# A change to a kernel

A Trainium2 kernel in Tile for eight cores. Each change is traced through the code before it is run; then its result is given, and at the end why.

## The inputs

From the reference program:

~~~python
kernel_name = 'mk_prb_d2_jaxref_r8_2aea45'
~~~

The reference program's inputs, by name, type and shape, before any split over the cores:

~~~text
L0_attn_qkv: bfloat16 [8, 256, 256]
L0_attn_in_proj: bfloat16 [768, 256]
L0_attn_in_proj_bias: bfloat16 [768]
L0_attn_out_w: bfloat16 [256, 256]
L0_attn_out_b: bfloat16 [256]
L0_attn_alibi_slopes: bfloat16 [16]
L0_ffn_Wg: bfloat16 [8, 256, 256]
L0_ffn_Wu: bfloat16 [8, 256, 256]
L0_ffn_Wd: bfloat16 [8, 256, 256]
L0_ffn_Wr: bfloat16 [256, 8]
L0_ffn_temperature: bfloat16 [1]
L1_attn_Wq: bfloat16 [16, 256, 16]
L1_attn_bq: bfloat16 [16, 16]
L1_attn_Wk: bfloat16 [16, 256, 16]
L1_attn_bk: bfloat16 [16, 16]
L1_attn_Wv: bfloat16 [16, 256, 16]
L1_attn_bv: bfloat16 [16, 16]
L1_attn_Wo: bfloat16 [256, 256]
L1_attn_bo: bfloat16 [256]
L1_ffn_W1: bfloat16 [1024, 256]
L1_ffn_b1: bfloat16 [1024]
L1_ffn_W2: bfloat16 [256, 1024]
L1_ffn_b2: bfloat16 [256]
~~~

## The kernel

This version passes the check below.

~~~python
import math
import concourse.tile as tile
from concourse import mybir
from concourse.kernels.custom_comms.mesh import tile_mesh_allgather_device
F32 = mybir.dt.float32
BF = mybir.dt.bfloat16
OP = mybir.AluOpType
AF = mybir.ActivationFunctionType
AX = mybir.AxisListType
GROUPS = [list(range(8))]
ALL = ("core_a", "core_b", "hbm")
NEG = -30000.0
GC = 1.0 / math.e
GL = 0.5 - math.log(4.0 / 3.0)
GU = 0.5
def input_shard_spec():
    return {
        "L0_attn_qkv": (ALL, None, None),
        "L1_ffn_W1": (ALL, None),
        "L1_ffn_W2": (None, ALL),
    }
USE_MAX = False
def kernel(tc, ins, outs):
    nc = tc.nc
    out = outs[0]
    ins = {k: v[tuple(slice(None) for _ in v.shape)] for k, v in ins.items()}
    V, S, G, PE, SP = nc.vector, nc.scalar, nc.gpsimd, nc.tensor, nc.sync
    with (
        tc.sbuf_pool(name="const", bufs=1) as cp,
        tc.sbuf_pool(name="work", bufs=1) as wp,
        tc.sbuf_pool(name="roll", bufs=3) as rp,
        tc.psum_pool(name="ps_sc", bufs=3) as psc,
        tc.psum_pool(name="ps_mm", bufs=1) as pmm,
        tc.psum_pool(name="ps_acc", bufs=1) as pacc,
        nc.allow_low_precision(reason="bf16 operands"),
        nc.allow_non_contiguous_dma(reason="small strided loads"),
    ):
        def mm(shape, dt=F32, name="mmt"):
            return pmm.tile(shape, dt, tag="mm", name=name)
        def sc(name="sct"):
            return psc.tile([128, 2, 512], F32, tag="sc", name=name)
        NOSYNC = mybir.DependencyInfo(mybir.DependencyClass.NoSync, mybir.DependencyReason.DATA)
        last_in = {}
        def after(inst, prev):
            tc.add_manual_dep(inst.ins, prev.ins.name, NOSYNC, reason="order")
        def chain(key, inst):
            if key in last_in:
                after(inst, last_in[key])
            last_in[key] = inst
            return inst
        keep = []
        def mul(t, o, lhsT, rhs, start):
            keep.append(t)
            return chain(id(t), PE.matmul(o, lhsT, rhs, start=start, stop=True, skip_group_check=True))
        def tr(t, o, src, idn):
            keep.append(t)
            return chain(id(t), PE.transpose(o, src, idn))
        S.preload_act_table(AF.Exp)
        x = cp.tile([128, 2, 256], BF, name="x")
        SP.dma_start(out=x[:], in_=ins["L0_attn_qkv"][0].rearrange("(t p) d -> p t d", p=128))
        inp = cp.tile([128, 6, 256], BF, name="inp")
        S.dma_start(out=inp[:], in_=ins["L0_attn_in_proj"].rearrange("(t p) d -> p t d", p=128))
        aug0 = cp.tile([128, 1024], BF, name="aug0")
        aug1 = cp.tile([128, 1024], BF, name="aug1")
        rows = cp.tile([128, 1024], BF, name="rows")
        V.memset(aug0[:], 0.0)
        V.memset(rows[:], 0.0)
        G.memset(aug1[:], 0.0)
        bias = ins["L0_attn_in_proj_bias"]
        hv = lambda a: a.rearrange("o (h j) -> o h j", j=32)
        slp = cp.tile([1, 16], BF, name="slp")
        SP.dma_start(out=slp[:], in_=ins["L0_attn_alibi_slopes"].unsqueeze(0))
        SP.dma_start(out=hv(aug0[0:1, :])[:, :, 0:16], in_=bias[0:512].unsqueeze(0).rearrange("o (h j) -> o h j", j=16))
        SP.dma_start(out=rows[0:1, 0:256], in_=bias[512:768].unsqueeze(0))
        wr = cp.tile([128, 2, 8], BF, name="wr")
        SP.dma_start(out=wr[:], in_=ins["L0_ffn_Wr"].rearrange("(c p) e -> p c e", p=128))
        temp = cp.tile([128, 1], BF, name="temp")
        SP.dma_start(out=temp[:], in_=ins["L0_ffn_temperature"].unsqueeze(0).to_broadcast([128, 1]))
        outw = cp.tile([128, 2, 256], BF, name="outw")
        S.dma_start(out=outw[:], in_=ins["L0_attn_out_w"].rearrange("(t p) d -> p t d", p=128))
        w1s = cp.tile([128, 256], BF, name="w1s")
        w2s = cp.tile([128, 2, 128], BF, name="w2s")
        wg, wu, wd = [], [], []
        for e2 in range(4):
            for lst, nm in ((wg, "Wg"), (wu, "Wu"), (wd, "Wd")):
                t = cp.tile([128, 2, 2, 256], BF, name=f"{nm}{e2}")
                SP.dma_start(out=t[:], in_=ins["L0_ffn_" + nm][2 * e2:2 * e2 + 2].rearrange("e (c p) f -> p e c f", p=128))
                lst += [t[:, 0], t[:, 1]]
            if e2 == 0:
                SP.dma_start(out=w1s[:], in_=ins["L1_ffn_W1"][:, :])
                SP.dma_start(out=w2s[:], in_=ins["L1_ffn_W2"].rearrange("(c p) h -> p c h", p=128))
                SP.dma_start(out=rows[0:1, 256:512], in_=ins["L0_attn_out_b"].unsqueeze(0))
        ident = cp.tile([128, 128], BF, name="ident")
        identf = cp.tile([128, 128], F32, name="identf")
        mhalf = cp.tile([128, 2], F32, name="mhalf")
        V.memset(identf[:], 0.0)
        G.memset(mhalf[:], -0.5)
        G.affine_select(out=identf[:], in_=identf[:], compare_op=OP.not_equal, fill=1.0, base=0, pattern=[[-1, 128]], channel_multiplier=1)
        V.tensor_copy(out=ident[:], in_=identf[:])
        onesm = cp.tile([128, 128], BF, name="onesm")
        V.memset(onesm[:], 1.0)
        onesf = cp.tile([128, 128], F32, name="onesf")
        V.memset(onesf[:], 1.0)
        posf = cp.tile([1, 256], F32, name="posf")
        G.iota(posf[:], pattern=[[1, 256]], base=0, channel_multiplier=0, allow_small_or_imprecise_dtypes=True)
        augr = cp.tile([128, 256], BF, name="augr")
        V.memset(augr[:], 0.0)
        V.memset(augr[0:1, :], 1.0)
        V.tensor_copy(out=augr[32:33, :], in_=posf[:])
        maskn = cp.tile([128, 128], BF, name="maskn")
        V.memset(maskn[:], 0.0)
        G.affine_select(out=maskn[:], in_=maskn[:], compare_op=OP.is_ge, fill=NEG, base=0, pattern=[[-1, 128]], channel_multiplier=1)
        ar = lambda t, p, n, j: hv(t[p:p + 1, n:n + 512])[:, :, j]
        V.tensor_scalar(out=ar(aug0, 0, 0, 16), in0=slp[:], scalar1=4.0, scalar2=None, op0=OP.mult)
        V.memset(ar(aug0, 32, 0, 18), 4.0)
        V.memset(ar(aug0, 32, 512, 16), 1.0)
        V.memset(ar(aug0, 0, 512, 17), 1.0)
        V.tensor_scalar(out=ar(aug0, 0, 512, 18), in0=slp[:], scalar1=-1.0, scalar2=None, op0=OP.mult)
        def layernorm(src, hi, full=None):
            st = wp.tile([128, 2, 6], F32, name="lnst")
            mv = wp.tile([128, 2, 2], F32, name="lnmv")
            rs = wp.tile([128, 2], F32, name="lnrs")
            for t in range(2):
                V.bn_stats(out=st[:, t, :], in_=src[:, t, :])
                V.bn_aggr(out=mv[:, t, :], in_=st[:, t, :])
            V.tensor_scalar(out=rs[:], in0=mv[:, :, 1], scalar1=1e-5, scalar2=None, op0=OP.add)
            G.tensor_tensor(out=rs[:], in0=rs[:], in1=mhalf[:], op=OP.pow)
            for dst in (hi, full):
                if dst is not None:
                    for t in range(2):
                        V.tensor_scalar(out=dst[:, t, :], in0=src[:, t, :], scalar1=mv[:, t, 0:1], scalar2=rs[:, t:t + 1], op0=OP.subtract, op1=OP.mult)
        def transposed(src, nm):
            dst = wp.tile([128, 2, 256], BF, name=nm)
            ps = mm([128, 2, 256], BF)
            for c in range(2):
                for t in range(2):
                    tr(ps, ps[:, c, t * 128:(t + 1) * 128], src[:, t, c * 128:(c + 1) * 128], ident[:])
            V.tensor_copy(out=dst[:], in_=ps[:])
            return dst
        def project_bias(aug, vrow):
            tiles = []
            for k in range(2):
                ps = sc()
                for g in range(4):
                    mul(ps, ps[:, g // 2, (g % 2) * 256:(g % 2 + 1) * 256], aug[:, k * 512 + g * 128:k * 512 + (g + 1) * 128], augr[:], start=(g % 2 == 0))
                tiles.append(ps)
            pv = sc()
            for t in range(2):
                mul(pv, pv[:, t, 0:256], augr[:, 0:128], rows[:, vrow:vrow + 256], start=True)
            return tiles, pv
        def project(pre, wq, wk, wv, xnT):
            tiles, pv = pre
            res = []
            for k, (w, nm, s) in enumerate(((wq, "q", 0.25), (wk, "k", 1.0))):
                dst = wp.tile([128, 4, 256], BF, name=f"{nm}T")
                ps = tiles[k]
                for g in range(4):
                    for c in range(2):
                        mul(ps, ps[:, g // 2, (g % 2) * 256:(g % 2 + 1) * 256], w[:, c, g * 128:(g + 1) * 128], xnT[:, c, :], start=False)
                S.activation(out=dst[:, 0:2, :].rearrange("p g q -> p (g q)"), in_=ps[:, 0, :], func=AF.Copy, scale=s)
                V.tensor_scalar(out=dst[:, 2:4, :].rearrange("p g q -> p (g q)"), in0=ps[:, 1, :], scalar1=s, scalar2=None, op0=OP.mult)
                res.append(dst)
            vaug = wp.tile([128, 2, 16, 17], BF, name="vaug")
            G.memset(vaug[:, :, :, 16], 1.0)
            for t in range(2):
                for c in range(2):
                    mul(pv, pv[:, t, 0:256], xnT[:, c, t * 128:(t + 1) * 128], wv[:, c, :], start=False)
            S.activation(out=vaug[:, :, :, 0:16], in_=pv[:, :, 0:256].rearrange("p t (h j) -> p t h j", j=16), func=AF.Copy)
            return res[0], res[1], vaug
        def subtract_max(qT, kT):
            mpad = wp.tile([128, 2, 4, 4, 32], BF, name="mpad")
            G.memset(mpad[:], 0.0)
            for sp in range(2):
                ps = sc()
                for i in range(2):
                    mul(ps, ps[:, i, :], ident[:], maskn[:].unsqueeze(1).to_broadcast([128, 4, 128]), start=True)
                for g in range(4):
                    for i in range(2):
                        s = sp * 2 + i
                        mul(ps, ps[:, i, g * 128:(g + 1) * 128], qT[32 * s:32 * s + 32, g, 0:128], kT[32 * s:32 * s + 32, g, 0:128], start=False)
                V.tensor_reduce(out=mpad[:, 0, :, sp * 2:sp * 2 + 2, 17].rearrange("p g s -> p s g"), in_=ps[:].rearrange("p i (g k) -> p i g k", g=4), axis=AX.X, op=OP.max, negate=True)
            for sp in range(2):
                for gp in range(2):
                    ps = sc()
                    for i in range(2):
                        mul(ps, ps[:, i, :].rearrange("p (g k) -> p g k", g=2)[:, :, 128:256], ident[:], maskn[:].unsqueeze(1).to_broadcast([128, 2, 128]), start=True)
                    for gl in range(2):
                        for i in range(2):
                            s, g = sp * 2 + i, gp * 2 + gl
                            mul(ps, ps[:, i, gl * 256:(gl + 1) * 256], qT[32 * s:32 * s + 32, g, 128:256], kT[32 * s:32 * s + 32, g, :], start=False)
                    V.tensor_reduce(out=mpad[:, 1, gp * 2:gp * 2 + 2, sp * 2:sp * 2 + 2, 17].rearrange("p g s -> p s g"), in_=ps[:].rearrange("p i (g k) -> p i g k", g=2), axis=AX.X, op=OP.max, negate=True)
            mT = mm([128, 4, 256], BF)
            for qt in range(2):
                for g in range(4):
                    tr(mT, mT[:, g, qt * 128:(qt + 1) * 128], mpad[:, qt, g, :, :].rearrange("p s j -> p (s j)"), ident[:])
            V.tensor_tensor(out=qT[:], in0=qT[:], in1=mT[:], op=OP.add)
        def attention(qT, kT, vaug, floor, exp_after=None):
            P0 = wp.tile([128, 2, 2, 2, 2, 256], BF, name="P0")
            P1 = wp.tile([128, 2, 2, 4, 128], BF, name="P1")
            lastexp = None
            def ex(o, i):
                nonlocal lastexp
                lastexp = S.activation(out=o, in_=i, func=AF.Exp)
                if exp_after is not None:
                    after(lastexp, exp_after)
            for sp in range(2):
                ps = sc()
                for g in range(4):
                    for i in range(2):
                        s = sp * 2 + i
                        mul(ps, ps[:, i, g * 128:(g + 1) * 128], kT[32 * s:32 * s + 32, g, 128:256], qT[32 * s:32 * s + 32, g, 128:256], start=True)
                ex(P1[:, sp].rearrange("p i g q -> p i (g q)"), ps[:])
                d1 = P1[:, sp].rearrange("p i g q -> p (i g) q")
                G.affine_select(out=d1, in_=d1, compare_op=OP.is_ge, fill=0.0, base=0, pattern=[[0, 8], [1, 128]], channel_multiplier=-1)
                for gp in range(2):
                    ps = sc()
                    for gl in range(2):
                        for i in range(2):
                            s, g = sp * 2 + i, gp * 2 + gl
                            mul(ps, ps[:, i, gl * 256:(gl + 1) * 256], kT[32 * s:32 * s + 32, g, 0:128], qT[32 * s:32 * s + 32, g, :], start=True)
                    ex(P0[:, sp, gp].rearrange("p i g q -> p i (g q)"), ps[:])
                    dg = P0[:, sp, gp, :, :, 0:128].rearrange("p i g q -> p (i g) q")
                    G.affine_select(out=dg, in_=dg, compare_op=OP.is_ge, fill=0.0, base=0, pattern=[[0, 4], [1, 128]], channel_multiplier=-1)
                if floor:
                    for gp in range(2):
                        ps = sc()
                        for i in range(2):
                            mul(ps, ps[:, i, :], onesm[:], P0[:, sp, gp, i].rearrange("p g q -> p (g q)"), start=True)
                            mul(ps, ps[:, i, :].rearrange("p (g q) -> p g q", g=2)[:, :, 128:256], onesm[:], P1[:, sp, i, gp * 2:gp * 2 + 2, :], start=False)
                        p0 = P0[:, sp, gp].rearrange("p i g q -> p i (g q)")
                        V.scalar_tensor_tensor(out=p0, in0=ps[:], scalar=1e-10, in1=p0, op0=OP.mult, op1=OP.max)
                        for i in range(2):
                            p1 = P1[:, sp, i, gp * 2:gp * 2 + 2, :]
                            V.scalar_tensor_tensor(out=p1, in0=ps[:, i, :].rearrange("p (g q) -> p g q", g=2)[:, :, 128:256], scalar=1e-10, in1=p1, op0=OP.mult, op1=OP.max)
            att = wp.tile([128, 2, 256], BF, name="att")
            if floor:
                cs = wp.tile([128, 256], F32, name="cs")
                ps = mm([128, 256])
                mul(ps, ps[:].rearrange("p (h j) -> p h j", j=16), onesm[:], vaug[:, 1, :, 0:16], start=True)
                S.activation(out=cs[:], in_=ps[:], func=AF.Copy, scale=1e-10)
            pv = sc()
            pvv = pv[:, :, 0:272].rearrange("p t (h j) -> p t h j", j=17)
            for qt in range(2):
                for h in range(16):
                    g, s = divmod(h, 4)
                    sp, i = divmod(s, 2)
                    gp, gl = divmod(g, 2)
                    mul(pv, pvv[:, qt, h, :], P0[:, sp, gp, i, gl, qt * 128:(qt + 1) * 128], vaug[:, 0, h, :], start=True)
                    if qt == 1:
                        mul(pv, pvv[:, qt, h, :], P1[:, sp, i, g, :], vaug[:, 1, h, :], start=False)
            ri = wp.tile([128, 2, 16], F32, name="ri")
            V.reciprocal(out=ri[:], in_=pvv[:, :, :, 16])
            for qt in range(2):
                rb = ri[:, qt, :].unsqueeze(2).to_broadcast([128, 16, 16])
                if floor and qt == 0:
                    af = wp.tile([128, 16, 16], F32, name="af")
                    V.tensor_tensor(out=af[:], in0=pvv[:, qt, :, 0:16], in1=rb, op=OP.mult)
                    V.tensor_tensor(out=att[:, qt, :], in0=af[:].rearrange("p h j -> p (h j)"), in1=cs[:], op=OP.add)
                else:
                    V.tensor_tensor(out=att[:, qt, :].rearrange("p (h j) -> p h j", j=16), in0=pvv[:, qt, :, 0:16], in1=rb, op=OP.mult)
            return att, lastexp
        xh = wp.tile([128, 2, 256], BF, name="xh")
        xn = wp.tile([128, 2, 256], F32, name="xn0")
        layernorm(x, xh, xn)
        xnT = transposed(xh, "xnT0")
        pre0 = project_bias(aug0, 0)
        wq0 = cp.tile([128, 2, 512], BF, name="wq0")
        wk0 = cp.tile([128, 2, 512], BF, name="wk0")
        wv0 = cp.tile([128, 2, 256], BF, name="wv0")
        ow0 = cp.tile([128, 2, 256], BF, name="ow0")
        G.memset(wq0[:], 0.0)
        G.memset(wk0[:], 0.0)
        def flip(k, dst):
            ps = mm([128, 2, 256], BF)
            for c in range(2):
                for j in range(2):
                    src = outw[:, j, c * 128:(c + 1) * 128] if k == 3 else inp[:, 2 * k + j, c * 128:(c + 1) * 128]
                    tr(ps, ps[:, c, j * 128:(j + 1) * 128], src, ident[:])
            if k < 2:
                S.activation(out=dst[:].rearrange("p c (h j) -> p c h j", j=32)[:, :, :, 0:16], in_=ps[:].rearrange("p c (h j) -> p c h j", j=16), func=AF.Copy)
            else:
                S.activation(out=dst[:], in_=ps[:], func=AF.Copy)
        for k, dst in enumerate((wq0, wk0, wv0)):
            flip(k, dst)
        qT, kT, vaug = project(pre0, wq0, wk0, wv0, xnT)
        xl = wp.tile([128, 2, 256], BF, name="xl")
        V.tensor_tensor(out=xl[:], in0=xn[:], in1=xh[:], op=OP.subtract)
        xlT = transposed(xl, "xlT")
        lg = mm([128, 2, 8])
        for t in range(2):
            n = 0
            for src in (xnT, xlT):
                for c in range(2):
                    mul(lg, lg[:, t, :], src[:, c, t * 128:(t + 1) * 128], wr[:, c, :], start=(n == 0))
                    n += 1
        T8 = lambda nm, n=8: wp.tile([128, 2, n], F32, name=nm)
        sct = wp.tile([128, 1], F32, name="sctmp")
        V.reciprocal(out=sct[:], in_=temp[:])
        V.tensor_scalar(out=sct[:], in0=sct[:], scalar1=0.5, scalar2=None, op0=OP.mult)
        inh = T8("inh")
        S.activation(out=inh[:], in_=lg[:], func=AF.Tanh, scale=sct[:])
        V.tensor_scalar(out=inh[:], in0=inh[:], scalar1=0.5, scalar2=0.5, op0=OP.mult, op1=OP.add)
        zone, dist = T8("zone"), T8("dist")
        V.tensor_scalar(out=dist[:], in0=inh[:], scalar1=-GC, scalar2=None, op0=OP.add)
        V.scalar_tensor_tensor(out=dist[:], in0=dist[:], scalar=-1.0, in1=dist[:], op0=OP.mult, op1=OP.max)
        wz = T8("wz")
        S.activation(out=wz[:], in_=dist[:], func=AF.Exp, scale=-10.0)
        fbv = T8("fbv", 16)
        V.memset(fbv[:], -1.0)
        for j in range(6):
            V.memset(fbv[:, :, 8 + j], -2.0 - j)
        S.activation(out=fbv[:, :, 0:8], in_=dist[:], func=AF.Exp, scale=-1.0 / 0.3)
        V.tensor_scalar(out=zone[:], in0=inh[:], scalar1=float(GL), scalar2=None, op0=OP.is_ge)
        V.scalar_tensor_tensor(out=zone[:], in0=inh[:], scalar=float(GU), in1=zone[:], op0=OP.is_le, op1=OP.mult)
        V.tensor_tensor(out=wz[:], in0=wz[:], in1=zone[:], op=OP.mult)
        top = T8("top")
        fr = T8("fr", 16)
        for t in range(2):
            V.max(out=top[:, t, :], in_=fbv[:, t, 0:8])
        V.tensor_copy(out=top[:, :, 2:8], in_=fbv[:, :, 8:14])
        for t in range(2):
            V.match_replace(out=fr[:, t, :], in_to_replace=top[:, t, :], in_values=fbv[:, t, :], imm_value=-100.0)
        fw = T8("fw")
        V.scalar_tensor_tensor(out=fw[:], in0=fr[:, :, 0:8], scalar=-100.0, in1=fbv[:, :, 0:8], op0=OP.is_equal, op1=OP.mult)
        ws, fs, no = T8("ws", 1), T8("fs", 1), T8("no", 1)
        bc8 = lambda a: a[:].to_broadcast([128, 2, 8])
        V.tensor_reduce(out=ws[:], in_=wz[:], axis=AX.X, op=OP.add)
        V.tensor_reduce(out=fs[:], in_=fw[:], axis=AX.X, op=OP.add)
        V.tensor_scalar(out=fs[:], in0=fs[:], scalar1=1e-8, scalar2=None, op0=OP.max)
        V.reciprocal(out=fs[:], in_=fs[:])
        V.tensor_scalar(out=no[:], in0=ws[:], scalar1=1e-8, scalar2=None, op0=OP.is_lt)
        V.tensor_tensor(out=fw[:], in0=fw[:], in1=bc8(fs), op=OP.mult)
        V.tensor_tensor(out=fw[:], in0=fw[:], in1=wz[:], op=OP.subtract)
        V.tensor_tensor(out=fw[:], in0=fw[:], in1=bc8(no), op=OP.mult)
        V.tensor_tensor(out=wz[:], in0=wz[:], in1=fw[:], op=OP.add)
        V.tensor_reduce(out=ws[:], in_=wz[:], axis=AX.X, op=OP.add)
        V.tensor_scalar(out=ws[:], in0=ws[:], scalar1=1e-8, scalar2=None, op0=OP.max)
        V.reciprocal(out=ws[:], in_=ws[:])
        wgt = wp.tile([128, 2, 8], BF, name="wgt")
        V.tensor_tensor(out=wgt[:], in0=wz[:], in1=bc8(ws), op=OP.mult)
        wb = wp.tile([128, 8, 256], BF, name="wb")
        for ep in range(4):
            ps = mm([128, 2, 256])
            for i in range(2):
                for t in range(2):
                    mul(ps, ps[:, i, t * 128:(t + 1) * 128], wgt[:, t, 2 * ep + i:2 * ep + i + 1].to_broadcast([128, 128]), ident[:], start=True)
            S.activation(out=wb[:, 2 * ep:2 * ep + 2, :], in_=ps[:], func=AF.Copy)
        acc = pacc.tile([128, 2, 256], F32, name="acc")
        mul(acc, acc[:], augr[:, 0:128], rows[:, 256:512].unsqueeze(1).to_broadcast([128, 2, 256]), start=True)
        if USE_MAX:
            subtract_max(qT, kT)
        att, lexp = attention(qT, kT, vaug, True)
        flip(3, ow0)
        attT = transposed(att, "attT")
        for t in range(2):
            for c in range(2):
                mul(acc, acc[:, t, :], attT[:, c, t * 128:(t + 1) * 128], ow0[:, c, :], start=False)
        for e in range(8):
            xw = rp.tile([128, 2, 256], BF, name="xw")
            (G if e in (2, 4, 6) else V).tensor_tensor(out=xw[:], in0=xnT[:], in1=wb[:, e:e + 1, :].to_broadcast([128, 2, 256]), op=OP.mult)
            ps = sc()
            for k, (w, src) in enumerate(((wg[e], xnT), (wu[e], xw))):
                for f in range(2):
                    for c in range(2):
                        mul(ps, ps[:, k, f * 256:(f + 1) * 256], w[:, c, f * 128:(f + 1) * 128], src[:, c, :], start=(c == 0))
            sg_ = rp.tile([128, 512], BF, name="silu")
            lsilu = S.activation(out=sg_[:], in_=ps[:, 0, :], func=AF.Silu)
            after(lsilu, lexp)
            hT = rp.tile([128, 2, 256], BF, name="hT")
            V.tensor_tensor(out=hT[:].rearrange("p f q -> p (f q)"), in0=sg_[:], in1=ps[:, 1, :], op=OP.mult)
            for t in range(2):
                for f in range(2):
                    mul(acc, acc[:, t, :], hT[:, f, t * 128:(t + 1) * 128], wd[e][:, f, :], start=False)
        x1 = wp.tile([128, 2, 256], F32, name="x1")
        for t in range(2):
            V.tensor_tensor(out=x1[:, t, :], in0=x[:, t, :], in1=acc[:, t, :], op=OP.add)
        SP.dma_start(out=hv(aug1[0:1, 0:512])[:, :, 0:16], in_=ins["L1_attn_bq"].unsqueeze(0))
        SP.dma_start(out=hv(aug1[0:1, 512:1024])[:, :, 0:16], in_=ins["L1_attn_bk"].unsqueeze(0))
        SP.dma_start(out=rows[0:1, 512:768], in_=ins["L1_attn_bv"].rearrange("h j -> (h j)").unsqueeze(0))
        SP.dma_start(out=rows[0:1, 768:1024], in_=ins["L1_attn_bo"].unsqueeze(0))
        G.memset(ar(aug1, 0, 512, 17), 1.0)
        b1t = cp.tile([128, 8], BF, name="b1t")
        SP.dma_start(out=b1t[:], in_=ins["L1_ffn_b1"].rearrange("(t p) -> p t", p=128))
        b1f = cp.tile([128, 8], F32, name="b1f")
        G.tensor_copy(out=b1f[:], in_=b1t[:])
        b2t = cp.tile([128, 256], BF, name="b2t")
        SP.dma_start(out=b2t[:], in_=ins["L1_ffn_b2"].unsqueeze(0).to_broadcast([128, 256]))
        wq1 = cp.tile([128, 2, 512], BF, name="wq1")
        wk1 = cp.tile([128, 2, 512], BF, name="wk1")
        wv1 = cp.tile([128, 2, 256], BF, name="wv1")
        wo1 = cp.tile([128, 2, 256], BF, name="wo1")
        G.memset(wq1[:], 0.0)
        G.memset(wk1[:], 0.0)
        for c in range(2):
            for t, nm in ((wq1, "Wq"), (wk1, "Wk")):
                SP.dma_start(out=t[:, c, :].rearrange("p (h j) -> p h j", j=32)[:, :, 0:16],
                             in_=ins["L1_attn_" + nm][:, c * 128:(c + 1) * 128, :].rearrange("h p j -> p h j"))
            SP.dma_start(out=wv1[:, c, :].rearrange("p (h j) -> p h j", j=16),
                         in_=ins["L1_attn_Wv"][:, c * 128:(c + 1) * 128, :].rearrange("h p j -> p h j"))
        SP.dma_start(out=wo1[:], in_=ins["L1_attn_Wo"].rearrange("(c p) d -> p c d", p=128))
        am = wp.tile([128, 2], F32, name="am")
        V.tensor_reduce(out=am[:, 0:1], in_=w1s[:], axis=AX.X, op=OP.max, apply_absolute_value=True)
        V.tensor_reduce(out=am[:, 1:2], in_=w2s[:], axis=AX.XY, op=OP.max, apply_absolute_value=True)
        ps = mm([1, 2, 128])
        for k in range(2):
            tr(ps, ps[:, k, :], am[:, k:k + 1], identf[:])
        amx = wp.tile([1, 2], F32, name="amx")
        V.tensor_reduce(out=amx[:], in_=ps[:], axis=AX.X, op=OP.max)
        amg = wp.tile([1, 8, 2], F32, name="amg")
        tile_mesh_allgather_device(tc, amg[:], amx[:], "R p f -> S p R f", replica_groups=GROUPS)
        ps = mm([128, 16])
        mul(ps, ps[:], onesf[0:1, :], amg[:].rearrange("p r f -> p (r f)"), start=True)
        dl = wp.tile([128, 2], F32, name="dl")
        V.tensor_reduce(out=dl[:], in_=ps[:].rearrange("p (r f) -> p f r", f=2), axis=AX.X, op=OP.max)
        V.tensor_scalar(out=dl[:], in0=dl[:], scalar1=0.05, scalar2=None, op0=OP.mult)
        ndl = wp.tile([128, 2], F32, name="ndl")
        V.tensor_scalar(out=ndl[:], in0=dl[:], scalar1=-1.0, scalar2=None, op0=OP.mult)
        stt = wp.tile([128, 4], F32, name="stt")
        nts = []
        for k, w in ((0, w1s[:]), (1, w2s[:].rearrange("p c h -> p (c h)"))):
            t1 = wp.tile([128, 256], BF, name="t1")
            nt = wp.tile([128, 256], BF, name=f"nt{k}")
            V.tensor_scalar(out=t1[:], in0=w, scalar1=dl[:, k:k + 1], scalar2=None, op0=OP.is_gt)
            V.scalar_tensor_tensor(out=nt[:], in0=w, scalar=ndl[:, k:k + 1], in1=t1[:], op0=OP.is_lt, op1=OP.subtract)
            pr = wp.tile([128, 256], F32, name="pr")
            V.tensor_tensor(out=pr[:], in0=w, in1=nt[:], op=OP.mult)
            V.tensor_reduce(out=stt[:, 2 * k:2 * k + 1], in_=pr[:], axis=AX.X, op=OP.add)
            V.tensor_reduce(out=stt[:, 2 * k + 1:2 * k + 2], in_=nt[:], axis=AX.X, op=OP.add, apply_absolute_value=True)
            nts.append(nt)
        ps = mm([1, 4])
        mul(ps, ps[:], onesf[:, 0:1], stt[:], start=True)
        ssm = wp.tile([1, 4], F32, name="ssm")
        V.tensor_copy(out=ssm[:], in_=ps[:])
        ssg = wp.tile([1, 8, 4], F32, name="ssg")
        tile_mesh_allgather_device(tc, ssg[:], ssm[:], "R p f -> S p R f", replica_groups=GROUPS)
        ps = mm([128, 32])
        mul(ps, ps[:], onesf[0:1, :], ssg[:].rearrange("p r f -> p (r f)"), start=True)
        sg = wp.tile([128, 4], F32, name="sg")
        V.tensor_reduce(out=sg[:], in_=ps[:].rearrange("p (r f) -> p f r", f=4), axis=AX.X, op=OP.add)
        cnt = wp.tile([128, 2], F32, name="cnt")
        V.tensor_scalar(out=cnt[:], in0=sg[:].rearrange("p (k f) -> p k f", f=2)[:, :, 1], scalar1=1.0, scalar2=None, op0=OP.max)
        V.reciprocal(out=cnt[:], in_=cnt[:])
        nal = wp.tile([128, 2], F32, name="nal")
        V.tensor_tensor(out=nal[:], in0=sg[:].rearrange("p (k f) -> p k f", f=2)[:, :, 0], in1=cnt[:], op=OP.mult)
        tmine = wp.tile([128, 512], BF, name="tmine")
        ps = mm([128, 512], BF)
        for c in range(2):
            tr(ps, ps[:, c * 128:(c + 1) * 128], nts[0][:, c * 128:(c + 1) * 128], ident[:])
        for c in range(2):
            tr(ps, ps[:, 256 + c * 128:256 + (c + 1) * 128], nts[1][:, c * 128:(c + 1) * 128], ident[:])
        S.activation(out=tmine[:], in_=ps[:], func=AF.Copy)
        tall = cp.tile([128, 8, 512], BF, name="tall")
        tile_mesh_allgather_device(tc, tall[:], tmine[:], "R p f -> S p R f", replica_groups=GROUPS)
        xn1 = wp.tile([128, 2, 256], BF, name="xn1")
        layernorm(x1, xn1)
        xnT1 = transposed(xn1, "xnT1")
        pre1 = project_bias(aug1, 512)
        qT, kT, vaug = project(pre1, wq1, wk1, wv1, xnT1)
        hg = wp.tile([128, 8, 256], BF, name="hg")
        for r4 in range(2):
            ps = sc()
            for i in range(4):
                r = 4 * r4 + i
                o = ps[:, i // 2, (i % 2) * 256:(i % 2 + 1) * 256]
                for c in range(2):
                    mul(ps, o, tall[:, r, c * 128:(c + 1) * 128], xnT1[:, c, :], start=(c == 0))
                lgelu = S.activation(out=hg[:, r, :], in_=o, func=AF.Gelu, scale=nal[:, 0:1], bias=b1f[:, r:r + 1])
        yps = mm([128, 2, 256])
        for t in range(2):
            for r in range(8):
                mul(yps, yps[:, t, :], hg[:, r, t * 128:(t + 1) * 128], tall[:, r, 256:512], start=(r == 0))
        y = wp.tile([128, 2, 256], F32, name="y")
        V.scalar_tensor_tensor(out=y[:], in0=yps[:], scalar=nal[:, 1:2], in1=b2t[:].unsqueeze(1).to_broadcast([128, 2, 256]), op0=OP.mult, op1=OP.add)
        ym = wp.tile([128, 1], F32, name="ym")
        V.tensor_reduce(out=ym[:], in_=y[:], axis=AX.XY, op=OP.max, apply_absolute_value=True)
        ps = mm([1, 128])
        tr(ps, ps[:], ym[:], identf[:])
        ymx = wp.tile([1, 1], F32, name="ymx")
        V.tensor_reduce(out=ymx[:], in_=ps[:], axis=AX.X, op=OP.max)
        ymg = wp.tile([1, 8, 1], F32, name="ymg")
        tile_mesh_allgather_device(tc, ymg[:], ymx[:], "R p f -> S p R f", replica_groups=GROUPS)
        if USE_MAX:
            subtract_max(qT, kT)
        att, _ = attention(qT, kT, vaug, False, exp_after=lgelu)
        attT = transposed(att, "attT")
        acc = pacc.tile([128, 2, 256], F32, name="acc")
        mul(acc, acc[:], augr[:, 0:128], rows[:, 768:1024].unsqueeze(1).to_broadcast([128, 2, 256]), start=True)
        for t in range(2):
            for c in range(2):
                mul(acc, acc[:, t, :], attT[:, c, t * 128:(t + 1) * 128], wo1[:, c, :], start=False)
        ps = mm([128, 8])
        mul(ps, ps[:], onesf[0:1, :], ymg[:].rearrange("p r f -> p (r f)"), start=True)
        qs = wp.tile([128, 1], F32, name="qs")
        V.tensor_reduce(out=qs[:], in_=ps[:], axis=AX.X, op=OP.max)
        V.tensor_scalar(out=qs[:], in0=qs[:], scalar1=float(1.0 / 7.0), scalar2=1e-8, op0=OP.mult, op1=OP.add)
        qi = wp.tile([128, 1], F32, name="qi")
        V.reciprocal(out=qi[:], in_=qs[:])
        MAGIC = 12582912.0
        q = wp.tile([128, 2, 256], F32, name="q")
        V.tensor_scalar(out=q[:], in0=y[:], scalar1=qi[:], scalar2=MAGIC, op0=OP.mult, op1=OP.add)
        V.tensor_scalar(out=q[:], in0=q[:], scalar1=-MAGIC, scalar2=7.0, op0=OP.add, op1=OP.min)
        V.tensor_scalar(out=q[:], in0=q[:], scalar1=-7.0, scalar2=qs[:], op0=OP.max, op1=OP.mult)
        V.tensor_tensor(out=q[:], in0=q[:], in1=x1[:], op=OP.add)
        fin = wp.tile([128, 2, 256], BF, name="fin")
        V.tensor_tensor(out=fin[:], in0=q[:], in1=acc[:], op=OP.add)
        every = wp.tile([128, 8, 512], BF, name="every")
        tile_mesh_allgather_device(tc, every[:], fin[:].rearrange("p t d -> p (t d)"), "R p f -> S p R f", replica_groups=GROUPS)
        for b in range(8):
            SP.dma_start(out=out[b].rearrange("(t p) d -> p t d", p=128), in_=every[:, b, :].rearrange("p (t d) -> p t d", t=2))
~~~

## The check

Each version is built for the chip and then run in the instruction-level simulator with its race detector on. The run must end, and the outputs must be finite and agree with the reference within bounds. A version can fail by a data race, a semaphore race, a deadlock, NaN or inf, wrong values, a read of memory that it has not written, or a refusal by the build. The simulator fills memory that was never written with NaN and refuses most reads of bytes that still belong to an earlier tile. Tile gives a tile its slot at its first write; tiles of one tag take their slots in the order in which the code first writes them, while other ready work may be reordered; a deadlock over slots is found when the kernel is built.

## Change 1, to the kernel above

~~~diff
--- before.py
+++ after.py
@@ -2,6 +2,7 @@
 import concourse.tile as tile
 from concourse import mybir
 from concourse.kernels.custom_comms.mesh import tile_mesh_allgather_device
+from concourse.replica_groups import get_cc_xor_peer_info
 F32 = mybir.dt.float32
 BF = mybir.dt.bfloat16
 OP = mybir.AluOpType
@@ -19,7 +20,7 @@
         "L1_ffn_W1": (ALL, None),
         "L1_ffn_W2": (None, ALL),
     }
-USE_MAX = False
+SUM_LO, SUM_HI = 1e-20, 1e30
 def kernel(tc, ins, outs):
     nc = tc.nc
     out = outs[0]
@@ -148,11 +149,11 @@
             for t in range(2):
                 mul(pv, pv[:, t, 0:256], augr[:, 0:128], rows[:, vrow:vrow + 256], start=True)
             return tiles, pv
-        def project(pre, wq, wk, wv, xnT):
+        def project(layer, pre, wq, wk, wv, xnT):
             tiles, pv = pre
             res = []
             for k, (w, nm, s) in enumerate(((wq, "q", 0.25), (wk, "k", 1.0))):
-                dst = wp.tile([128, 4, 256], BF, name=f"{nm}T")
+                dst = wp.tile([128, 4, 256], BF, name=f"{nm}T{layer}")
                 ps = tiles[k]
                 for g in range(4):
                     for c in range(2):
@@ -160,7 +161,7 @@
                 S.activation(out=dst[:, 0:2, :].rearrange("p g q -> p (g q)"), in_=ps[:, 0, :], func=AF.Copy, scale=s)
                 V.tensor_scalar(out=dst[:, 2:4, :].rearrange("p g q -> p (g q)"), in0=ps[:, 1, :], scalar1=s, scalar2=None, op0=OP.mult)
                 res.append(dst)
-            vaug = wp.tile([128, 2, 16, 17], BF, name="vaug")
+            vaug = wp.tile([128, 2, 16, 17], BF, name=f"vaug{layer}")
             G.memset(vaug[:, :, :, 16], 1.0)
             for t in range(2):
                 for c in range(2):
@@ -194,7 +195,7 @@
                 for g in range(4):
                     tr(mT, mT[:, g, qt * 128:(qt + 1) * 128], mpad[:, qt, g, :, :].rearrange("p s j -> p (s j)"), ident[:])
             V.tensor_tensor(out=qT[:], in0=qT[:], in1=mT[:], op=OP.add)
-        def attention(qT, kT, vaug, floor, exp_after=None):
+        def attention(qT, kT, vaug, floor, exp_after=None, safe=None):
             P0 = wp.tile([128, 2, 2, 2, 2, 256], BF, name="P0")
             P1 = wp.tile([128, 2, 2, 4, 128], BF, name="P1")
             lastexp = None
@@ -249,6 +250,11 @@
                     if qt == 1:
                         mul(pv, pvv[:, qt, h, :], P1[:, sp, i, g, :], vaug[:, 1, h, :], start=False)
             ri = wp.tile([128, 2, 16], F32, name="ri")
+            if safe is not None:
+                lo = wp.tile([128, 2, 16], F32, name="lo")
+                V.tensor_scalar(out=lo[:], in0=pvv[:, :, :, 16], scalar1=SUM_LO, scalar2=None, op0=OP.is_ge)
+                V.scalar_tensor_tensor(out=lo[:], in0=pvv[:, :, :, 16], scalar=SUM_HI, in1=lo[:], op0=OP.is_le, op1=OP.mult)
+                V.tensor_reduce(out=safe, in_=lo[:], axis=AX.XY, op=OP.add)
             V.reciprocal(out=ri[:], in_=pvv[:, :, :, 16])
             for qt in range(2):
                 rb = ri[:, qt, :].unsqueeze(2).to_broadcast([128, 16, 16])
@@ -282,7 +288,7 @@
                 S.activation(out=dst[:], in_=ps[:], func=AF.Copy)
         for k, dst in enumerate((wq0, wk0, wv0)):
             flip(k, dst)
-        qT, kT, vaug = project(pre0, wq0, wk0, wv0, xnT)
+        qT, kT, vaug = project(0, pre0, wq0, wk0, wv0, xnT)
         xl = wp.tile([128, 2, 256], BF, name="xl")
         V.tensor_tensor(out=xl[:], in0=xn[:], in1=xh[:], op=OP.subtract)
         xlT = transposed(xl, "xlT")
@@ -345,35 +351,39 @@
                 for t in range(2):
                     mul(ps, ps[:, i, t * 128:(t + 1) * 128], wgt[:, t, 2 * ep + i:2 * ep + i + 1].to_broadcast([128, 128]), ident[:], start=True)
             S.activation(out=wb[:, 2 * ep:2 * ep + 2, :], in_=ps[:], func=AF.Copy)
-        acc = pacc.tile([128, 2, 256], F32, name="acc")
-        mul(acc, acc[:], augr[:, 0:128], rows[:, 256:512].unsqueeze(1).to_broadcast([128, 2, 256]), start=True)
-        if USE_MAX:
-            subtract_max(qT, kT)
-        att, lexp = attention(qT, kT, vaug, True)
         flip(3, ow0)
-        attT = transposed(att, "attT")
-        for t in range(2):
-            for c in range(2):
-                mul(acc, acc[:, t, :], attT[:, c, t * 128:(t + 1) * 128], ow0[:, c, :], start=False)
-        for e in range(8):
-            xw = rp.tile([128, 2, 256], BF, name="xw")
-            (G if e in (2, 4, 6) else V).tensor_tensor(out=xw[:], in0=xnT[:], in1=wb[:, e:e + 1, :].to_broadcast([128, 2, 256]), op=OP.mult)
-            ps = sc()
-            for k, (w, src) in enumerate(((wg[e], xnT), (wu[e], xw))):
-                for f in range(2):
-                    for c in range(2):
-                        mul(ps, ps[:, k, f * 256:(f + 1) * 256], w[:, c, f * 128:(f + 1) * 128], src[:, c, :], start=(c == 0))
-            sg_ = rp.tile([128, 512], BF, name="silu")
-            lsilu = S.activation(out=sg_[:], in_=ps[:, 0, :], func=AF.Silu)
-            after(lsilu, lexp)
-            hT = rp.tile([128, 2, 256], BF, name="hT")
-            V.tensor_tensor(out=hT[:].rearrange("p f q -> p (f q)"), in0=sg_[:], in1=ps[:, 1, :], op=OP.mult)
-            for t in range(2):
-                for f in range(2):
-                    mul(acc, acc[:, t, :], hT[:, f, t * 128:(t + 1) * 128], wd[e][:, f, :], start=False)
-        x1 = wp.tile([128, 2, 256], F32, name="x1")
-        for t in range(2):
-            V.tensor_tensor(out=x1[:, t, :], in0=x[:, t, :], in1=acc[:, t, :], op=OP.add)
+        def attention_and_experts(true_max, safe):
+            acc = pacc.tile([128, 2, 256], F32, name="acc")
+            mul(acc, acc[:], augr[:, 0:128], rows[:, 256:512].unsqueeze(1).to_broadcast([128, 2, 256]), start=True)
+            if true_max:
+                subtract_max(qT, kT)
+            att, lexp = attention(qT, kT, vaug, True, safe=safe)
+            attT = transposed(att, "attT")
+            for t in range(2):
+                for c in range(2):
+                    mul(acc, acc[:, t, :], attT[:, c, t * 128:(t + 1) * 128], ow0[:, c, :], start=False)
+            for e in range(8):
+                xw = rp.tile([128, 2, 256], BF, name="xw")
+                (G if e in (2, 4, 6) else V).tensor_tensor(out=xw[:], in0=xnT[:], in1=wb[:, e:e + 1, :].to_broadcast([128, 2, 256]), op=OP.mult)
+                ps = sc()
+                for k, (w, src) in enumerate(((wg[e], xnT), (wu[e], xw))):
+                    for f in range(2):
+                        for c in range(2):
+                            mul(ps, ps[:, k, f * 256:(f + 1) * 256], w[:, c, f * 128:(f + 1) * 128], src[:, c, :], start=(c == 0))
+                sg_ = rp.tile([128, 512], BF, name="silu")
+                lsilu = S.activation(out=sg_[:], in_=ps[:, 0, :], func=AF.Silu)
+                after(lsilu, lexp)
+                hT = rp.tile([128, 2, 256], BF, name="hT")
+                V.tensor_tensor(out=hT[:].rearrange("p f q -> p (f q)"), in0=sg_[:], in1=ps[:, 1, :], op=OP.mult)
+                for t in range(2):
+                    for f in range(2):
+                        mul(acc, acc[:, t, :], hT[:, f, t * 128:(t + 1) * 128], wd[e][:, f, :], start=False)
+            x1 = wp.tile([128, 2, 256], F32, name="x1")
+            for t in range(2):
+                V.tensor_tensor(out=x1[:, t, :], in0=x[:, t, :], in1=acc[:, t, :], op=OP.add)
+            return x1
+        safe = wp.tile([128, 2], F32, name="safe")
+        x1 = attention_and_experts(False, safe[:, 0:1])
         SP.dma_start(out=hv(aug1[0:1, 0:512])[:, :, 0:16], in_=ins["L1_attn_bq"].unsqueeze(0))
         SP.dma_start(out=hv(aug1[0:1, 512:1024])[:, :, 0:16], in_=ins["L1_attn_bk"].unsqueeze(0))
         SP.dma_start(out=rows[0:1, 512:768], in_=ins["L1_attn_bv"].rearrange("h j -> (h j)").unsqueeze(0))
@@ -451,59 +461,94 @@
         S.activation(out=tmine[:], in_=ps[:], func=AF.Copy)
         tall = cp.tile([128, 8, 512], BF, name="tall")
         tile_mesh_allgather_device(tc, tall[:], tmine[:], "R p f -> S p R f", replica_groups=GROUPS)
-        xn1 = wp.tile([128, 2, 256], BF, name="xn1")
-        layernorm(x1, xn1)
-        xnT1 = transposed(xn1, "xnT1")
-        pre1 = project_bias(aug1, 512)
-        qT, kT, vaug = project(pre1, wq1, wk1, wv1, xnT1)
-        hg = wp.tile([128, 8, 256], BF, name="hg")
-        for r4 in range(2):
-            ps = sc()
-            for i in range(4):
-                r = 4 * r4 + i
-                o = ps[:, i // 2, (i % 2) * 256:(i % 2 + 1) * 256]
+        def layer1(x1, true_max, safe):
+            xn1 = wp.tile([128, 2, 256], BF, name="xn1")
+            layernorm(x1, xn1)
+            xnT1 = transposed(xn1, "xnT1")
+            pre1 = project_bias(aug1, 512)
+            qT, kT, vaug = project(1, pre1, wq1, wk1, wv1, xnT1)
+            hg = wp.tile([128, 8, 256], BF, name="hg")
+            for r4 in range(2):
+                ps = sc()
+                for i in range(4):
+                    r = 4 * r4 + i
+                    o = ps[:, i // 2, (i % 2) * 256:(i % 2 + 1) * 256]
+                    for c in range(2):
+                        mul(ps, o, tall[:, r, c * 128:(c + 1) * 128], xnT1[:, c, :], start=(c == 0))
+                    lgelu = S.activation(out=hg[:, r, :], in_=o, func=AF.Gelu, scale=nal[:, 0:1], bias=b1f[:, r:r + 1])
+            yps = mm([128, 2, 256])
+            for t in range(2):
+                for r in range(8):
+                    mul(yps, yps[:, t, :], hg[:, r, t * 128:(t + 1) * 128], tall[:, r, 256:512], start=(r == 0))
+            y = wp.tile([128, 2, 256], F32, name="y")
+            V.scalar_tensor_tensor(out=y[:], in0=yps[:], scalar=nal[:, 1:2], in1=b2t[:].unsqueeze(1).to_broadcast([128, 2, 256]), op0=OP.mult, op1=OP.add)
+            ym = wp.tile([128, 1], F32, name="ym")
+            V.tensor_reduce(out=ym[:], in_=y[:], axis=AX.XY, op=OP.max, apply_absolute_value=True)
+            ps = mm([1, 128])
+            tr(ps, ps[:], ym[:], identf[:])
+            ymx = wp.tile([1, 1], F32, name="ymx")
+            V.tensor_reduce(out=ymx[:], in_=ps[:], axis=AX.X, op=OP.max)
+            ymg = wp.tile([1, 8, 1], F32, name="ymg")
+            tile_mesh_allgather_device(tc, ymg[:], ymx[:], "R p f -> S p R f", replica_groups=GROUPS)
+            if true_max:
+                subtract_max(qT, kT)
+            att, _ = attention(qT, kT, vaug, False, exp_after=lgelu, safe=safe)
+            attT = transposed(att, "attT")
+            acc = pacc.tile([128, 2, 256], F32, name="acc")
+            mul(acc, acc[:], augr[:, 0:128], rows[:, 768:1024].unsqueeze(1).to_broadcast([128, 2, 256]), start=True)
+            for t in range(2):
                 for c in range(2):
-                    mul(ps, o, tall[:, r, c * 128:(c + 1) * 128], xnT1[:, c, :], start=(c == 0))
-                lgelu = S.activation(out=hg[:, r, :], in_=o, func=AF.Gelu, scale=nal[:, 0:1], bias=b1f[:, r:r + 1])
-        yps = mm([128, 2, 256])
-        for t in range(2):
-            for r in range(8):
-                mul(yps, yps[:, t, :], hg[:, r, t * 128:(t + 1) * 128], tall[:, r, 256:512], start=(r == 0))
-        y = wp.tile([128, 2, 256], F32, name="y")
-        V.scalar_tensor_tensor(out=y[:], in0=yps[:], scalar=nal[:, 1:2], in1=b2t[:].unsqueeze(1).to_broadcast([128, 2, 256]), op0=OP.mult, op1=OP.add)
-        ym = wp.tile([128, 1], F32, name="ym")
-        V.tensor_reduce(out=ym[:], in_=y[:], axis=AX.XY, op=OP.max, apply_absolute_value=True)
-        ps = mm([1, 128])
-        tr(ps, ps[:], ym[:], identf[:])
-        ymx = wp.tile([1, 1], F32, name="ymx")
-        V.tensor_reduce(out=ymx[:], in_=ps[:], axis=AX.X, op=OP.max)
-        ymg = wp.tile([1, 8, 1], F32, name="ymg")
-        tile_mesh_allgather_device(tc, ymg[:], ymx[:], "R p f -> S p R f", replica_groups=GROUPS)
-        if USE_MAX:
-            subtract_max(qT, kT)
-        att, _ = attention(qT, kT, vaug, False, exp_after=lgelu)
-        attT = transposed(att, "attT")
-        acc = pacc.tile([128, 2, 256], F32, name="acc")
-        mul(acc, acc[:], augr[:, 0:128], rows[:, 768:1024].unsqueeze(1).to_broadcast([128, 2, 256]), start=True)
-        for t in range(2):
-            for c in range(2):
-                mul(acc, acc[:, t, :], attT[:, c, t * 128:(t + 1) * 128], wo1[:, c, :], start=False)
-        ps = mm([128, 8])
-        mul(ps, ps[:], onesf[0:1, :], ymg[:].rearrange("p r f -> p (r f)"), start=True)
-        qs = wp.tile([128, 1], F32, name="qs")
-        V.tensor_reduce(out=qs[:], in_=ps[:], axis=AX.X, op=OP.max)
-        V.tensor_scalar(out=qs[:], in0=qs[:], scalar1=float(1.0 / 7.0), scalar2=1e-8, op0=OP.mult, op1=OP.add)
-        qi = wp.tile([128, 1], F32, name="qi")
-        V.reciprocal(out=qi[:], in_=qs[:])
-        MAGIC = 12582912.0
-        q = wp.tile([128, 2, 256], F32, name="q")
-        V.tensor_scalar(out=q[:], in0=y[:], scalar1=qi[:], scalar2=MAGIC, op0=OP.mult, op1=OP.add)
-        V.tensor_scalar(out=q[:], in0=q[:], scalar1=-MAGIC, scalar2=7.0, op0=OP.add, op1=OP.min)
-        V.tensor_scalar(out=q[:], in0=q[:], scalar1=-7.0, scalar2=qs[:], op0=OP.max, op1=OP.mult)
-        V.tensor_tensor(out=q[:], in0=q[:], in1=x1[:], op=OP.add)
-        fin = wp.tile([128, 2, 256], BF, name="fin")
-        V.tensor_tensor(out=fin[:], in0=q[:], in1=acc[:], op=OP.add)
+                    mul(acc, acc[:, t, :], attT[:, c, t * 128:(t + 1) * 128], wo1[:, c, :], start=False)
+            ps = mm([128, 8])
+            mul(ps, ps[:], onesf[0:1, :], ymg[:].rearrange("p r f -> p (r f)"), start=True)
+            qs = wp.tile([128, 1], F32, name="qs")
+            V.tensor_reduce(out=qs[:], in_=ps[:], axis=AX.X, op=OP.max)
+            V.tensor_scalar(out=qs[:], in0=qs[:], scalar1=float(1.0 / 7.0), scalar2=1e-8, op0=OP.mult, op1=OP.add)
+            qi = wp.tile([128, 1], F32, name="qi")
+            V.reciprocal(out=qi[:], in_=qs[:])
+            MAGIC = 12582912.0
+            q = wp.tile([128, 2, 256], F32, name="q")
+            V.tensor_scalar(out=q[:], in0=y[:], scalar1=qi[:], scalar2=MAGIC, op0=OP.mult, op1=OP.add)
+            V.tensor_scalar(out=q[:], in0=q[:], scalar1=-MAGIC, scalar2=7.0, op0=OP.add, op1=OP.min)
+            V.tensor_scalar(out=q[:], in0=q[:], scalar1=-7.0, scalar2=qs[:], op0=OP.max, op1=OP.mult)
+            V.tensor_tensor(out=q[:], in0=q[:], in1=x1[:], op=OP.add)
+            fin = wp.tile([128, 2, 256], BF, name="fin")
+            V.tensor_tensor(out=fin[:], in0=q[:], in1=acc[:], op=OP.add)
+            return fin
+        fin = layer1(x1, False, safe[:, 1:2])
+        ps = mm([1, 2])
+        mul(ps, ps[:], onesf[:, 0:1], safe[:], start=True)
+        sfm = wp.tile([1, 1], F32, name="sfm")
+        V.tensor_reduce(out=sfm[:], in_=ps[:], axis=AX.X, op=OP.add)
+        sfg = wp.tile([1, 8, 1], F32, name="sfg")
+        tile_mesh_allgather_device(tc, sfg[:], sfm[:], "R p f -> S p R f", replica_groups=GROUPS)
+        sfs = wp.tile([1, 1], F32, name="sfs")
+        V.tensor_reduce(out=sfs[:], in_=sfg[:].rearrange("p r f -> p (r f)"), axis=AX.X, op=OP.add)
+        sfi = wp.tile([1, 1], mybir.dt.int32, name="sfi")
+        V.tensor_copy(out=sfi[:], in_=sfs[:])
         every = wp.tile([128, 8, 512], BF, name="every")
-        tile_mesh_allgather_device(tc, every[:], fin[:].rearrange("p t d -> p (t d)"), "R p f -> S p R f", replica_groups=GROUPS)
-        for b in range(8):
-            SP.dma_start(out=out[b].rearrange("(t p) d -> p t d", p=128), in_=every[:, b, :].rearrange("p (t d) -> p t d", t=2))
+        with tc.collective(replica_groups=GROUPS, shared_outs=[every[:]], sems=1, alternate_barrier_sems=True) as cc:
+            cc.wait_entry_barrier(synchronizes=[every[:]])
+            (recv,) = cc.sems
+            view = lambda t: t.rearrange("p (t d) -> p t d", t=2)
+            row = lambda b: out[b].rearrange("(t p) d -> p t d", p=128)
+            for arm in tc.SwitchCoreId([mybir.EngineType.Pool, mybir.EngineType.SP, mybir.EngineType.Activation], n=128):
+                r = arm.logical % 8
+                to0 = lambda k: get_cc_xor_peer_info(arm.logical - r + k, k, node_id_4=arm.node_id_4)
+                if r:
+                    peer = to0(r)
+                    cc.remote_dma(every[:, r, :], fin[:].rearrange("p t d -> p (t d)"), remote_sem=recv, pid=peer.peer_pid,
+                                  routing_id=peer.peer_routing_id, dma_engine_mask=peer.peer_dma_mask)
+                else:
+                    SP.dma_start(out=row(0), in_=fin[:])
+                    cc.wait_inc(recv, sum(to0(k).peer_dma_mask.bit_count() for k in range(1, 8)), acquire=[every[:]])
+                    for b in range(1, 8):
+                        (S if b % 2 else SP).dma_start(out=row(b), in_=view(every[:, b, :]))
+        count = nc.values_load(sfi[:], min_val=0, max_val=65536)
+        with tc.If(count < 65536):
+            x1 = attention_and_experts(True, None)
+            fin = layer1(x1, True, None)
+            again = wp.tile([128, 8, 512], BF, name="again")
+            tile_mesh_allgather_device(tc, again[:], fin[:].rearrange("p t d -> p (t d)"), "R p f -> S p R f", replica_groups=GROUPS)
+            for b in range(8):
+                SP.dma_start(out=out[b].rearrange("(t p) d -> p t d", p=128), in_=again[:, b, :].rearrange("p (t d) -> p t d", t=2))
~~~

### Trace

1. The diff, in order.
   - An import is added, `get_cc_xor_peer_info`. `USE_MAX` goes and `SUM_LO, SUM_HI` arrive.
   - `project` takes `layer`, so the tags become qT0/kT0/vaug0 and qT1/kT1/vaug1.
   - `attention` takes `safe`. It gets a tile `lo` [128,2,16] and three VectorE instructions before the reciprocal.
   - `flip(3, ow0)` moves ahead of `acc` and the attention.
   - Layer 0's attention and experts become `attention_and_experts`; a tile `safe` [128,2] is new.
   - Layer 1 becomes `layer1`.
   - A count is formed: sfm, an all-gather into sfg, sfs, sfi.
   - The last all-gather becomes a hand-written gather to rank 0 with one semaphore, `recv`.
   - `values_load` and `tc.If(count < 65536)` hold a second pass with the true maximum and a tile `again`.

2. New names in `project`. Could something still read the old tag, or must qT0 outlive layer 1? The branch's `attention_and_experts(True, None)` reads `qT, kT, vaug` from the enclosing scope, which are layer 0's. `layer1` binds its own local `qT, kT, vaug`, so the outer names are not rebound. With separate tags, layer 1 does not overwrite qT0. The growth is 2+2+about 1 KiB per partition, with `again` adding 8 KiB and `mpad` 2 KiB; the weight tiles are 12 x 2 KiB, and tall and every 8 KiB each, so the 208 KiB limit is far off.

3. The new instructions in `attention`. `pvv[:, :, :, 16]` is a PSUM read of shape [128,2,16], fp32. `V.tensor_scalar(... is_ge)` writes all of `lo`. `scalar_tensor_tensor` has in0 in PSUM and in1=lo in SBUF, one PSUM tensor input, as the Trainium skill's PSUM page allows. The reduce over XY writes one column, `safe[:, 0:1]` in layer 0 and `safe[:, 1:2]` in layer 1. All PE writes of `pv` precede these reads through Tile's dependency on the tile, and the reciprocal after them reads the same bytes. Both columns of `safe` are therefore written before `mul(ps, ps[:], onesf[:, 0:1], safe[:], start=True)`.

4. The move of `flip(3, ow0)`. It takes the single mm slot after the four wb tiles; attention's `cs` takes it next, then `transposed(att)`. Does any mm tile stay open across another's first write? The flip's tile ends with its activation to ow0, needing only outw and ident, both loaded. `cs` ends with its copy and attT's ends with its copy. `acc` sits in its own bank. No cycle of slots. PSUM stays 3x2+1+1 = 8 banks.

5. The count by hand. `lo` holds 32 ones per partition per layer if all sums are in range. The ones-matmul gives 128*32 = 4096 per column, the reduce over [1,2] gives 8192, and the gather over eight cores gives 8*8192 = 65536, which is the constant in `count < 65536` and the upper bound in `values_load`. All are small integers, exact in fp32. sfg is filled by the gather before sfs reads it. The int32 copy is an SBUF write, so no PSUM rule applies.

6. Is the branch taken? A sum would have to leave [1e-20, 1e30]. Each causal row includes its own key; layer 0 has the ALiBi terms slope*(k-q), which vanish on the diagonal. The version before computed these sums without a maximum and passed, in bf16 probabilities. A sum below 1e-20 would need a logit near -46 for every allowed key, and one above 1e30 a logit near 69. Nothing in the lines suggests that for a layer-normed input. Every core has the same total, so all cores branch alike and a collective in the branch cannot be entered by only some of them.

7. The branch must still be built. `subtract_max` was not built before. Mask matmul: output `ps[:, i, :]` has 512 columns, rhs [128,4,128] has 512 elements; the shapes differ in rank but not in count. For the second query tile, the mask with start=True writes columns 128:256 of each half, clearing the bank's bits; the score matmul then overwrites columns 0:128 and adds on 128:256, as the skill's PSUM page states for `first_mm`. Could two row tiles meet in one bank? Bank i of a `ps` gets only s = sp*2+i, one row tile, beside full-K masks. `mT` is [128,4,256] bf16, 2 KiB, one bank. `mpad` is memset before the column-17 writes. Row 17 of kT is 1 in both layers: `ar(aug0, 0, 512, 17)` and `ar(aug1, 0, 512, 17)`. Whether the builder accepts the rank difference is not shown.

8. The rank-0 gather. On core r (1 to 7) `remote_dma(every[:, r, :], fin)` goes to `to0(r)`, the xor-r peer of core r, which is 0. For r=1: 1^1=0; r=4: 4^4=0; r=7: 7^7=0. The destinations are seven disjoint 512-element rows. Row 0 of `every` is written by nobody, but nobody reads it: core 0 stores row(0) from `fin[:]`, shapes p t d on both sides.

9. Semaphore and ordering there. Does the wait equal the increments? Core 0 waits for the sum over k=1..7 of `to0(k).peer_dma_mask.bit_count()`, from the same call each sender uses for `dma_engine_mask`. The skill's DMA page says each participating engine's last descriptor adds one after its data; with one increment per masked engine the total is met only when all seven have landed. There is a single wait at the full total, so no partial sum can satisfy it. May a sender write before core 0 is ready? `cc.wait_entry_barrier(synchronizes=[every[:]])` precedes the switch on all cores. `acquire=[every[:]]` orders the S and SP stores after the wait. Pool, SP and Activation are exactly the queues in the switch.

10. Does a core other than 0 need its own `out`? Cores 1 to 7 now never write `out` unless the branch runs. Which core's output is compared is not in the printed lines. Outside the branch, the rewritten code makes rank 0 the sole writer consistently.

11. `fin` and `out` in the branch reuse names that the first gather reads or writes. Those are tile and tensor accesses which Tile orders, and with count 65536 they do not execute.

12. Weighing. No step ends in a fault: the slots, the count and the new operands close. The riskiest access is the store of `every[:, b, :]` on core 0, closed by `cc.wait_inc(... acquire=[every[:]])` after the entry barrier. Residual doubt lies in the outputs of cores 1 to 7 and in building the branch. The forecast is that the version passes.

Verdict before the run: it passes the check (chance of passing: 70 in 100).

### Result

The version passed the check.

## Why change 1 passed

A near version deadlocked:

~~~text
concourse.bass_interp.DeadlockException: Deadlock detected!
Tile vaug_847 (needed by I-848, InstMemset from kernel.py::165) is waiting for a slot of tag 'vaug' (without tag= or offset=, a tile's tag is its name) of pool 'work' (bufs=1); all of that tag's slots are held by vaug_272.
Tile qT_825 (needed by I-834, InstActivation from kernel.py::161) is waiting for a slot of tag 'qT' (without tag= or offset=, a tile's tag is its name) of pool 'work' (bufs=1); all of that tag's slots are held by qT_250.
[cut]
~~~

From that version to this one:

~~~diff
--- before.py
+++ after.py
@@ -150,9 +150,9 @@
                 mul(pv, pv[:, t, 0:256], augr[:, 0:128], rows[:, vrow:vrow + 256], start=True)
             return tiles, pv
-        def project(pre, wq, wk, wv, xnT):
+        def project(layer, pre, wq, wk, wv, xnT):
             tiles, pv = pre
             res = []
             for k, (w, nm, s) in enumerate(((wq, "q", 0.25), (wk, "k", 1.0))):
-                dst = wp.tile([128, 4, 256], BF, name=f"{nm}T")
+                dst = wp.tile([128, 4, 256], BF, name=f"{nm}T{layer}")
                 ps = tiles[k]
                 for g in range(4):
@@ -162,5 +162,5 @@
                 V.tensor_scalar(out=dst[:, 2:4, :].rearrange("p g q -> p (g q)"), in0=ps[:, 1, :], scalar1=s, scalar2=None, op0=OP.mult)
                 res.append(dst)
-            vaug = wp.tile([128, 2, 16, 17], BF, name="vaug")
+            vaug = wp.tile([128, 2, 16, 17], BF, name=f"vaug{layer}")
             G.memset(vaug[:, :, :, 16], 1.0)
             for t in range(2):
@@ -289,5 +289,5 @@
         for k, dst in enumerate((wq0, wk0, wv0)):
             flip(k, dst)
-        qT, kT, vaug = project(pre0, wq0, wk0, wv0, xnT)
+        qT, kT, vaug = project(0, pre0, wq0, wk0, wv0, xnT)
         xl = wp.tile([128, 2, 256], BF, name="xl")
         V.tensor_tensor(out=xl[:], in0=xn[:], in1=xh[:], op=OP.subtract)
@@ -467,5 +467,5 @@
             xnT1 = transposed(xn1, "xnT1")
             pre1 = project_bias(aug1, 512)
-            qT, kT, vaug = project(pre1, wq1, wk1, wv1, xnT1)
+            qT, kT, vaug = project(1, pre1, wq1, wk1, wv1, xnT1)
             hg = wp.tile([128, 8, 256], BF, name="hg")
             for r4 in range(2):
~~~

The easiest place to break is the reuse of layer 0's projections after layer 1 has run. `attention_and_experts(True, None)` inside `tc.If(count < 65536)` reads the outer `qT, kT, vaug`, so those tiles stay live past the first `layer1` call. Pool `work` has `bufs=1`, and a tile's tag is its name.

In the near version both layers named the tiles `f"{nm}T"` and `"vaug"`. The message shows the result: `vaug_847`, needed by I-848 (InstMemset), and `qT_825`, needed by I-834 (InstActivation), wait for slots held by `vaug_272` and `qT_250`. The memset matches `G.memset(vaug[:, :, :, 16], 1.0)` and the activation the Copy into `dst`. The holders are layer 0's tiles, since the repair only moves layer 0 and layer 1 to separate tags, and the tags of layer 1 are still written twice: they cannot be released before the branch's reads, and the branch cannot run ahead of layer 1, since its `count` is formed from `safe`, whose column `safe[:, 1:2]` layer 1's `attention` writes.

The lines that keep it right are `name=f"{nm}T{layer}"` and `name=f"vaug{layer}"`, with `project(0, ...)` and `project(1, ...)`. Layer 1 then first writes a slot of another tag. Its second call reuses `qT1`, `kT1`, `vaug1`, whose earlier readers all precede it. The passing kernel before the change had no later read of layer 0's tiles, so one tag served both layers. The message shows the one slot per tag and its holder; Tile releases a tile only after all its accessors.

On a chip. No chip run of this version is shown, and a pass in the simulator leaves that open.

The trace in hindsight. The forecast was right. Step 2 decided it: the branch reads layer 0's names, and separate tags keep layer 1 off them. It spoke of overwriting; under Tile the danger is a slot that is never freed, as the message shows.

Step 9 is false in "There is a single wait at the full total": `cc.wait_inc` executes no wait by default; it declares the count, and core 0's later reads of `every` wait for it. The stores are still ordered.

The result settles the doubts about building `subtract_max` and the outputs of cores 1 to 7. Whether the branch executed is not shown.

To carry over. When a later block, such as a conditional second pass, reads tiles again, check each single-slot tag for another tile first written between the original write and that late read.
